# A change to a kernel

A Trainium2 kernel in raw Bass. Each change is traced through the code before it is run; then its result is given, and at the end why.

## The inputs

From the reference program:

~~~python
kernel_name = 'mk_xattn_seq_d1_seqx_r4_ef9d15'
~~~

The reference program's inputs, by name, type and shape:

~~~text
x: float32 [4, 512, 512]
ctx_2048: float32 [4, 64, 512]
L0_xattn_ln1_scale: float32 [512]
L0_xattn_ln1_offset: float32 [512]
L0_xattn_wq1: float32 [512, 2048]
L0_xattn_bq1: float32 [2048]
L0_xattn_wk1: float32 [512, 2048]
L0_xattn_bk1: float32 [2048]
L0_xattn_wv1: float32 [512, 2048]
L0_xattn_bv1: float32 [2048]
L0_xattn_wo1: float32 [2048, 512]
L0_xattn_bo1: float32 [512]
L0_xattn_bias_k1: float32 [1, 1, 16, 128]
L0_xattn_bias_v1: float32 [1, 1, 16, 128]
L0_xattn_ln2_scale: float32 [512]
L0_xattn_ln2_offset: float32 [512]
L0_xattn_wq2: float32 [512, 2048]
L0_xattn_bq2: float32 [2048]
L0_xattn_wk2: float32 [512, 2048]
L0_xattn_bk2: float32 [2048]
L0_xattn_wv2: float32 [512, 2048]
L0_xattn_bv2: float32 [2048]
L0_xattn_wo2: float32 [2048, 512]
L0_xattn_bo2: float32 [512]
L0_xattn_bias_k2: float32 [1, 1, 16, 128]
L0_xattn_bias_v2: float32 [1, 1, 16, 128]
L0_xattn_ln_mlp_scale: float32 [512]
L0_xattn_ln_mlp_offset: float32 [512]
L0_xattn_w_fc1: float32 [512, 2048]
L0_xattn_b_fc1: float32 [2048]
L0_xattn_w_fc2: float32 [2048, 512]
L0_xattn_b_fc2: float32 [512]
~~~

## The kernel

This version passes the check below. Parts that the changes do not touch are left out, as marked.

~~~python
import concourse.bass as bass
from concourse import mybir
from contextlib import ExitStack
F32 = mybir.dt.float32
F16 = mybir.dt.float16
U32 = mybir.dt.uint32
ALU = mybir.AluOpType
ACT = mybir.ActivationFunctionType
AX = mybir.AxisListType
RMAX = bass.bass_isa.ReduceOp.max
P = 128
B, Q, S, D, H, K, F = 4, 512, 64, 512, 16, 128, 2048
LAYERS = 2
C = D // P
TPB = Q // P
NT_ALL = B * TPB
HS = H * S
BS = B * S
J = HS // P
FC = F // P
# ... lines 21 to 31 stand in the diff
V_ALL = V_MLP + 2 * C + FC
def wait_past(eng, sem, count):
    if not isinstance(count, int) or count > 0:
# ... lines 35 to 41 stand in the diff
        def sem(name):
            return ctx.enter_context(nc.semaphore(name))
        store = sb("store", [P, (2 * MB + SPARE) * BLK])
# ... lines 45 to 54 left out
        vec = sb("vec", [P, V_ALL])
# ... lines 56 to 63 left out
        top = sb("top", [P, 2, H])
# ... lines 65 to 70 stand in the diff
        dn = sb("dn", [P, 16])
        UP_LN, UP_M, UP_VW, UP_W1, UP_W2, UP_G = 0, 3, 4, 5, 6, 7
        DN_L, DN_VW, DN_F1, DN_F2 = 8, 9, 10, 11
        bound = sb("bound", [P, 4])
        ring = [ring_or_ls[:, s] for s in range(2)]
# ... lines 76 to 78 left out
        halves = store[:].bitcast(F16)
# ... lines 80 to 84 left out
        pairs = [ctx.enter_context(nc.psum_tensor(f"pair{s}", [P, 2 * BLK], F32)) for s in range(2)]
        singles = [ctx.enter_context(nc.psum_tensor(f"single{s}", [P, 2 * BLK], F32)) for s in range(1)]
        ptp = singles[0]
        acc = ctx.enter_context(nc.psum_tensor("acc", [P, BLK], F32))
        ntp = ctx.enter_context(nc.psum_tensor("ntp", [P, BLK], F32))
# ... lines 90 to 99 stand in the diff
        s_acc0 = sem("s_acc0")
        s_dve = sem("s_dve")
        s_dve_loop = sem("s_dve_loop")
        s_lm = sem("s_lm")
        s_gm = sem("s_gm")
        s_up = sem("s_up")
        s_kv_mm = sem("s_kv_mm")
# ... lines 107 to 109 left out
        s_prep_mm = sem("s_prep_mm")
        s_prep = sem("s_prep")
        s_mag = sem("s_mag")
        s_crow = sem("s_crow")
        s_crow_mm = sem("s_crow_mm")
        s_crow_ok = sem("s_crow_ok")
        s_hi = sem("s_hi")
        s_lo = sem("s_lo")
# ... lines 118 to 126 left out
        s_L = sem("s_L")
# ... lines 128 to 138 left out
        s_tp = sem("s_tp")
        s_pt_hi = sem("s_pt_hi")
        s_pt = sem("s_pt")
        s_pv = sem("s_pv")
        s_xc = sem("s_xc")
        s_xr = sem("s_xr")
        s_fc1 = sem("s_fc1")
        s_gelu = sem("s_gelu")
        s_ghi = sem("s_ghi")
        s_g = sem("s_g")
        s_fc2 = sem("s_fc2")
        s_y = sem("s_y")
        s_passed = [sem(f"s_passed{e}") for e in range(3)]
        block = ctx.enter_context(nc.Block())
        def prep_use(l, phase, h):
            return 2 * H * l + H * phase + h
        def split_base(l, what):
# ... lines 156 to 205 stand in the diff
                sp.wait_ge(s_y, i + 1)
                alone(sp, s_passed[2])
                sp.dma_start(y_v[:, bass.ds(i, 1), :].squeeze(1), x[:, bass.ds(i, 1), :].squeeze(1)).then_inc(s_out, 16)
            sp.wait_ge(s_out, 16 * NT_ALL)
        @block.gpsimd
        def _(pool):
# ... lines 212 to 217 left out
                            pattern=[[-1, P]], channel_multiplier=1).then_inc(s_const, 1)
# ... lines 219 to 228 stand in the diff
                    g.tensor_tensor(hi, src, up[:, col:col + 1].to_broadcast([P, BLK]), ALU.mult).then_inc(s_hi, 1)
            def rstd_of(n):
                pool.wait_ge(s_mv, n + 1)
                alone(pool, s_passed[0])
                g.tensor_scalar(ve[:], mv[:, 1:2], EPS, 1.0, ALU.add, ALU.mult).then_inc(s_ve, 1)
                pool.wait_ge(s_ve, n + 1)
                g.tensor_tensor(rstd[:], ve[:], neg_half[:], ALU.pow).then_inc(s_rstd, 1)
            def split_h(n, hi, lo, moves=False):
                pool.wait_ge(s_h32, n + 1)
                alone(pool, s_passed[0])
                src = xh[:].rearrange("p (c q) -> p c q", c=C)
                if moves:
                    g.tensor_tensor(hi, src, ones[:].unsqueeze(1).to_broadcast([P, C, P]), ALU.mult).then_inc(s_hhi, 1)
                else:
                    g.tensor_scalar(hi, src, 1.0, 1.0, ALU.mult, ALU.mult).then_inc(s_hhi, 1)
                pool.wait_ge(s_hhi, n + 1)
                alone(pool, s_passed[0])
                g.tensor_tensor(lo, src, hi, ALU.subtract).then_inc(s_h, 1)
            def add_crow(n, tile, ready):
                pool.wait_ge(s_xh, n + 1)
                if ready > LAYERS:
                    pool.wait_ge(s_row, 16 * ready)
                else:
# ... lines 252 to 283 stand in the diff
                            rstd_of(base + n)
                        wait_past(pool, s_L, base + n - 1)
                        split_h(base + n, hT[:, t % 2, 0], hT[:, t % 2, 1])
                    if t == -1:
# ... lines 288 to 334 stand in the diff
            pool_batch(B - 1, False)
        @block.scalar
        def _(act):
# ... lines 338 to 351 left out
            def head_m(l, h, slot):
                n = H * l + h
                act.wait_ge(s_qkb_mm, n + 1)
                a.activation(qk_bias[:].rearrange("p (b n) -> p b n", b=B)[:, :, bass.ds(h * S, S)],
                             acc[:, 0:BS].rearrange("p (b s) -> p b s", b=B), ACT.Copy,
                             scale=QK_SCALE).then_inc(s_qkb, 1)
                act.wait_ge(s_prep_mm, prep_use(l, 0, h) + 1)
                a.activation(m_out[:, :, :, bass.ds(h * S, S)],
                             pairs[slot][:].rearrange("p (c b s) -> p c b s", c=C, b=B),
                             ACT.Copy).then_inc(s_prep, 1)
            def head_vw(l, h, hh, slot):
                act.wait_ge(s_prep_mm, prep_use(l, 1, h) + 1)
                for par in range(2):
                    src = pairs[slot][S * par:S * (par + 1), :].rearrange("p (g n) -> p g n", g=2)
                    last = a.activation(vw_out[S * slot:S * (slot + 1), par::2, hh, :], src, ACT.Copy)
                last.then_inc(s_prep, 1)
            def affine(n, vector):
                act.wait_ge(s_nt, n + 1)
                for c in range(C):
# ... lines 371 to 388 stand in the diff
                    for j in range(2):
                        head_kv(l, 1, 2 * r + j + 1, (j + 1) % 2)
                        head_vw(l, 2 * r + j, r, j)
# ... lines 392 to 397 left out
                def act_step(r, t):
                    if t >= 1:
                        n = base + 4 * r + t - 1
                        for k in range(2):
                            act.wait_ge(s_tp, 2 * n + k + 1)
                            wait_past(act, s_pv, n)
                            a.activation(pt[:, 0, k * BLK:(k + 1) * BLK], ptp[:, k * BLK:(k + 1) * BLK],
# ... lines 405 to 410 stand in the diff
                        act.wait_ge(s_top, n + 1)
# ... lines 412 to 417 stand in the diff
                    for j in range(4):
                        act_step(r, LOOP_T0 + j)
# ... lines 420 to 441 stand in the diff
            act_batch(B - 1, False)
        @block.vector
        def _(dve):
            v = nc.vector
            chained = [0]
            def link(instruction):
                chained[0] += 1
                instruction.then_inc(s_dve, 1)
                dve.wait_ge(s_dve, chained[0])
            def power(src, at, n=1):
                p_ap = dn[:, at:at + n]
                link(v.tensor_scalar(p_ap.bitcast(U32), src.bitcast(U32), EXP_MASK, None, ALU.bitwise_and))
                link(v.tensor_scalar(p_ap, p_ap, 2.0 ** -80, None, ALU.max))
                link(v.reciprocal(up[:, at:at + n], p_ap))
                link(v.tensor_scalar(up[:, at:at + n], up[:, at:at + n], TOP, None, ALU.mult))
                return v.tensor_scalar(p_ap, p_ap, 1.0 / TOP, None, ALU.mult)
# ... lines 458 to 473 left out
            link(power(bound[:, 0:3], UP_LN, 3))
# ... lines 475 to 487 stand in the diff
                    dve.wait_ge(s_xr, n - NT_ALL + 1)
                v.bn_stats(stats[:], x[:, bass.ds(tile, 1), :].squeeze(1)).then_inc(s_bn, 1)
# ... lines 490 to 499 stand in the diff
                                apply_absolute_value=True).then_inc(s_mag, 1)
# ... lines 501 to 511 stand in the diff
                v.tensor_scalar(dn[:, DN_L:DN_L + 1], dn[:, DN_L:DN_L + 1], 1.0, None,
                                ALU.mult).then_inc(s_up, 1)
# ... lines 514 to 526 stand in the diff
                if l == 0:
                    v_heads(0, 0)
                    with dve.Fori(1, H // 2 - 1) as r:
                        v_heads(r, r)
# ... lines 531 to 539 stand in the diff
                link(power(gm[:, 0:1], UP_VW))
# ... lines 541 to 547 stand in the diff
                def dve_step(r, t):
                    if t >= 1:
                        n = base + 4 * r + t - 1
                        for k in range(2):
# ... lines 552 to 563 stand in the diff
                        n = base + 4 * r + t + 1
# ... lines 565 to 572 left out
                        v.tensor_reduce(top[:, slot], heads, AX.X, ALU.max).then_inc(s_top0, 1)
                        dve.wait_ge(s_top0, n + 1)
# ... lines 575 to 587 stand in the diff
                        v.tensor_reduce(tot[:, slot], ls[slot].rearrange("p (h s) -> p h s", h=H), AX.X,
                                        ALU.add).then_inc(s_sum, 1)
                        dve.wait_ge(s_sum, n + 1)
                        dve.wait_ge(s_etop, n + 1)
                        v.tensor_tensor(tot[:, slot], tot[:, slot], etop[:, slot], ALU.add).then_inc(s_tot, 1)
                        dve.wait_ge(s_tot, n + 1)
# ... lines 594 to 599 stand in the diff
                    for j in range(4):
                        dve_step(r, LOOP_T0 + j)
# ... lines 602 to 642 stand in the diff
                    dve.wait_ge(s_xc, base + i + 1)
                    v.scalar_tensor_tensor(x[:, bass.ds(i, 1), :].squeeze(1), pairs[q // 2][:, (q % 2) * BLK:(q % 2 + 1) * BLK],
                                           dn[:, DN_F2:DN_F2 + 1], x[:, bass.ds(i, 1), :].squeeze(1), ALU.mult, ALU.add).then_inc(s_y, 1)
# ... lines 646 to 650 left out
        def _(pe):
# ... lines 652 to 664 stand in the diff
                if isinstance(h, int) and h == 0:
                    wait_past(pe, s_xr, NT_ALL * l)
# ... lines 667 to 680 stand in the diff
                last.then_inc(s_prep_mm, 1)
            def transposes(n):
                pe.wait_ge(s_xh, n + 1)
                wait_past(pe, s_h32, n)
                for c in range(C):
                    last = t_.transpose(ntp[:, c * P:(c + 1) * P], xh[:, c * P:(c + 1) * P], ident[:])
                last.then_inc(s_nt, 1)
            pe.wait_ge(s_const, 1)
            for l in range(LAYERS):
                base = NT_ALL * l
                uses = H * l
                pe.wait_ge(s_ctx, 16 * (l + 1))
# ... lines 693 to 715 stand in the diff
                pe.wait_ge(s_prep, prep_use(l + 1, 0, 0))
                def pe_step(r, t):
# ... lines 718 to 725 left out
                    if t + 1 < NT_ALL:
# ... lines 727 to 732 left out
                        for c in range(C):
                            for half, mhalf in ((0, 0), (0, 1), (1, 0)):
                                for g in range(2):
                                    at = (b * 2 * C + 2 * c + g) * 2 * BLK + mhalf * BLK
                                    last = t_.matmul(pairs[slot][:, g * BLK:(g + 1) * BLK], hT[:, slot, half, c, :],
                                                     halves[:, bass.ds(at, BLK)], start=(c == 0 and half + mhalf == 0),
                                                     stop=(c == C - 1 and half == 1))
# ... lines 740 to 745 stand in the diff
                        pe.wait_ge(s_pt, 2 * n + 2)
                        pe.wait_ge(s_lo, split_base(l, 1) + J * (b + 1))
                        pe.wait_ge(s_crow_ok, l + 1)
                        wait_past(pe, s_xr, n)
                        for j in range(J):
                            for half, vhalf in ((0, 0), (0, 1), (1, 0)):
                                at = (MB + b * J + j) * 2 * BLK + vhalf * BLK
# ... lines 753 to 758 stand in the diff
                    for j in range(4):
                        pe_step(r, LOOP_T0 + j)
# ... lines 761 to 774 stand in the diff
                    for whalf, half in ((0, 0), (0, 1), (1, 0)):
                        at = (f * 2 + whalf) * BLK + c * P
                        src = mlp_rows_at(b, half)[:, c, :]
# ... lines 778 to 780 left out
            def fc2(b, f):
                n = FC * b + f
                pe.wait_ge(s_g, n + 1)
                pe.wait_ge(s_lo, split_base(LAYERS, 0) + FC + f + 1)
                if f == 0:
# ... lines 786 to 792 stand in the diff
                last.then_inc(s_fc2, 1)
# ... lines 794 to 805 left out
def kernel(**inputs):
# ... lines 807 to 810 left out
    def by_chunk(v):
# ... lines 812 to 819 stand in the diff
            cols.append(by_chunk(w[name].reshape(-1)))
    for name in ("ln_mlp_scale", "ln_mlp_offset", "b_fc1"):
        cols.append(by_chunk(w[name]))
# ... lines 823 to 834 stand in the diff
    args = [nc.dram_tensor(k + "_dram", v.shape, F32, kind="ExternalInput").ap() for k, v in arrays.items()]
# ... lines 836 to 839 left out
~~~

## The check

Each version is built for the chip and then run in the instruction-level simulator with its race detector on. The run must end, and the outputs must be finite and agree with the reference within bounds. A version can fail by a data race, a semaphore race, a deadlock, NaN or inf, wrong values, a read of memory that it has not written, or a refusal by the build. The simulator fills memory that was never written with NaN and refuses most reads of bytes that still belong to an earlier tile.

## Change 1, to the kernel above

~~~diff
--- before.py
+++ after.py
@@ -21,11 +21,15 @@
 BLK = 512
 MB = B * C * HS // BLK
 SPARE = 2
+WPARTS = 4
+WB = FC // WPARTS
+W2_AT = MB + 6
 EPS = 1e-5
 QK_SCALE = float(K) ** -0.5
 TOP = 2.0 ** 14
 LN_MAX = 23.0
 EXP_MASK = 0x7F800000
+MLP_AHEAD = 4
 V_BQ, V_BK, V_BV, V_BIASK, V_BIASV, V_LNS, V_LNO = 0, H, 2 * H, 3 * H, 4 * H, 5 * H, 5 * H + C
 V_LAYER = 5 * H + 2 * C
 V_MLP = LAYERS * V_LAYER
@@ -35,7 +39,7 @@
         eng.wait_ge(sem, count)
 def alone(eng, passed):
     eng.sem_inc(passed, 1)
-def program(nc, x_d, ctx_d, wkq_d, wvo_d, vec_d, rows_d, w1_d, w2_d, y_d):
+def program(nc, x_d, ctx_d, w_d, vec_d, rows_d, w12_d, y_d):
     with ExitStack() as ctx:
         def sb(name, shape, dt=F32):
             return ctx.enter_context(nc.sbuf_tensor(name, shape, dt))
@@ -65,6 +69,7 @@
         etop = sb("etop", [P, 2, H])
         tot = sb("tot", [P, 2, H])
         mx = sb("mx", [P, 2, H])
+        mw = sb("mw", [P, 2 * WPARTS])
         lm = sb("lm", [P, 8])
         gm = sb("gm", [P, 8])
         up = sb("up", [P, 16])
@@ -90,10 +95,13 @@
         s_vec = sem("s_vec")
         s_x = [sem(f"s_x{b}") for b in range(B)]
         s_ctx = sem("s_ctx")
-        s_ring = [sem(f"s_ring{s}") for s in range(2)]
+        s_ring_a = [sem(f"s_ring_a{s}") for s in range(2)]
+        s_ring_b = [sem(f"s_ring_b{s}") for s in range(2)]
         s_row = sem("s_row")
-        s_w1 = sem("s_w1")
-        s_w2 = sem("s_w2")
+        s_wm = sem("s_wm")
+        s_wm_mag = sem("s_wm_mag")
+        s_w1 = [sem(f"s_w1_{n}") for n in range(WPARTS)]
+        s_w2 = [sem(f"s_w2_{n}") for n in range(WPARTS)]
         s_out = sem("s_out")
         s_ident0 = sem("s_ident0")
         s_const = sem("s_const")
@@ -156,50 +164,81 @@
             return 2 * MB * l + MB * what
         LOOP_T0, LOOP_STEPS = 2, NT_ALL - 4
         def mlp_rows_at(b, half):
-            at = (2 * MB + 2 * J * b + J + C * half) * BLK
+            slot = MB if isinstance(b, int) and b == 0 else FC + C * b
+            at = (2 * slot + C * half) * BLK
             return halves[:, bass.ds(at, C * Q)].rearrange("p (c t) -> p c t", c=C)
         def mlp_dst(b, half, q):
             return mlp_rows_at(b, half)[:, :, q * P:(q + 1) * P]
+        def mlp_block(k):
+            if k < FC:
+                return s_w1[k // WB], k, UP_W1
+            return s_w2[(k - FC) // WB], W2_AT + k - FC, UP_W2
+        def early_blocks(l, t):
+            parts = {14: range(0, 6), 15: range(6, 12), 16: range(12, FC + MLP_AHEAD)}
+            return parts.get(t, ()) if l == LAYERS - 1 else ()
+        def late_blocks(f):
+            return range(FC + MLP_AHEAD + f, min(FC + MLP_AHEAD + f + 1, 2 * FC))
+        def early_rows(l, t):
+            return {14: (0, 1), 15: (2,), 16: (3,)}.get(t, ()) if l == LAYERS - 1 else ()
         @block.sync
         def _(sp):
             sp.dma_start(vec[:], vec_d).then_inc(s_vec, 16)
             sp.dma_start(ctx_or_pt[:], ctx_d).then_inc(s_ctx, 16)
             x_v = x_d.rearrange("(i p) d -> p i d", p=P)
             y_v = y_d.rearrange("(i p) d -> p i d", p=P)
-            def load_weights(l, phase, h, slot, r):
-                wait_past(sp, s_prep_mm, prep_use(l, phase, h) - 1)
+            def load_a(l, u, slot):
+                wait_past(sp, s_kv_mm, 2 * H * l + u - 1)
                 alone(sp, s_passed[2])
-                src = (wkq_d, wvo_d)[phase][l, h]
-                sp.dma_start(ring[slot], src).then_inc(s_ring[slot], 16)
+                sp.dma_start(ring[slot][:, 0:D], w_d[l, u][:, 0:D]).then_inc(s_ring_a[slot], 16)
+            def load_b(l, u, slot, crow_too):
+                if crow_too:
+                    sp.wait_ge(s_crow, H * l + u - H - 1)
+                    alone(sp, s_passed[2])
+                wait_past(sp, s_prep_mm, 2 * H * l + u - 1)
+                alone(sp, s_passed[2])
+                sp.dma_start(ring[slot][:, D:2 * D], w_d[l, u][:, D:2 * D]).then_inc(s_ring_b[slot], 16)
             for l in range(LAYERS):
                 if l:
                     sp.wait_ge(s_tp, 2 * (NT_ALL * l - 1))
-                    load_weights(l, 0, 0, 0, 0)
+                    load_a(l, 0, 0)
+                    sp.wait_ge(s_tp, 2 * NT_ALL * l)
+                    load_a(l, 1, 1)
                     sp.wait_ge(s_pv, NT_ALL * l)
                     sp.dma_start(ctx_or_pt[:], ctx_d).then_inc(s_ctx, 16)
-                    load_weights(l, 0, 1, 1, 0)
                 else:
-                    load_weights(l, 0, 0, 0, 0)
-                    load_weights(l, 0, 1, 1, 0)
+                    load_a(l, 0, 0)
+                    load_a(l, 1, 1)
+                load_b(l, 0, 0, False)
+                load_a(l, 2, 0)
+                load_b(l, 1, 1, False)
+                if l == 0:
                     for b in range(B):
                         sp.dma_start(x[:, b * TPB:(b + 1) * TPB, :],
                                      x_v[:, b * TPB:(b + 1) * TPB, :]).then_inc(s_x[b], 16)
                 sp.wait_ge(s_acc0, l + 1)
                 sp.dma_start(crow[0:1, :], rows_d[l:l + 1, :]).then_inc(s_row, 16)
+                load_a(l, 3, 1)
                 with sp.Fori(1, H // 2) as r:
                     for j in range(2):
-                        load_weights(l, 0, 2 * r + j, j, r)
-                load_weights(l, 1, 0, 0, 0)
-                load_weights(l, 1, 1, 1, 0)
-                with sp.Fori(1, H // 2) as r:
+                        load_b(l, 2 * r + j, j, False)
+                        load_a(l, 2 * r + j + 2, j)
+                for u in (H, H + 1):
+                    load_b(l, u, u % 2, False)
+                    load_a(l, u + 2, u % 2)
+                with sp.Fori(H // 2 + 1, H - 1) as r:
                     for j in range(2):
-                        sp.wait_ge(s_crow, H * l + 2 * r + j - 1)
-                        alone(sp, s_passed[2])
-                        load_weights(l, 1, 2 * r + j, j, r)
+                        load_b(l, 2 * r + j, j, True)
+                        load_a(l, 2 * r + j + 2, j)
+                for u in (2 * H - 2, 2 * H - 1):
+                    load_b(l, u, u % 2, True)
             sp.wait_ge(s_L, NT_ALL * LAYERS - TPB)
-            sp.dma_start(store[:, SPARE * BLK:(SPARE + FC) * BLK], w1_d).then_inc(s_w1, 16)
-            sp.wait_ge(s_L, NT_ALL * LAYERS)
-            sp.dma_start(store[:, (SPARE + FC) * BLK:(SPARE + 2 * FC) * BLK], w2_d).then_inc(s_w2, 16)
+            for n in range(WPARTS):
+                at = (SPARE + n * WB) * BLK
+                sp.dma_start(store[:, at:at + WB * BLK], w12_d[:, n * WB * BLK:(n + 1) * WB * BLK]).then_inc(s_w1[n], 16)
+            sp.wait_ge(s_pv, NT_ALL * LAYERS - TPB)
+            for n in range(WPARTS):
+                at = (W2_AT + SPARE + n * WB) * BLK
+                sp.dma_start(store[:, at:at + WB * BLK], w12_d[:, (FC + n * WB) * BLK:(FC + (n + 1) * WB) * BLK]).then_inc(s_w2[n], 16)
             sp.wait_ge(s_xc, NT_ALL * LAYERS)
             sp.dma_start(crow[:], rows_d[LAYERS:LAYERS + 1, :].to_broadcast([P, D])).then_inc(s_row, 16)
             with sp.Fori(0, NT_ALL) as i:
@@ -219,10 +258,10 @@
             def all_max(n, count, cols=1):
                 pool.wait_ge(s_lm, count)
                 g.partition_all_reduce(gm[:, 0:cols], lm[:, 0:cols], P, RMAX).then_inc(s_gm, 1)
-            def split_hi(base, k, col):
-                wait_past(pool, s_lo, base + k - 1)
-                hi, src = halves[:, bass.ds(k * 2 * BLK, BLK)], store[:, bass.ds((k + SPARE) * BLK, BLK)]
-                if isinstance(k, int):
+            def split_hi(count, slot, col):
+                wait_past(pool, s_lo, count - 1)
+                hi, src = halves[:, bass.ds(slot * 2 * BLK, BLK)], store[:, bass.ds((slot + SPARE) * BLK, BLK)]
+                if isinstance(slot, int):
                     g.tensor_scalar(hi, src, up[:, col:col + 1], 1.0, ALU.mult, ALU.mult).then_inc(s_hi, 1)
                 else:
                     alone(pool, s_passed[0])
@@ -252,32 +291,44 @@
                     pool.wait_ge(s_crow_ok, ready)
                 alone(pool, s_passed[0])
                 g.tensor_tensor(x[:, bass.ds(tile, 1), :].squeeze(1), x[:, bass.ds(tile, 1), :].squeeze(1), crow[:], ALU.add).then_inc(s_xc, 1)
+            def mlp_rows(b, q, part=None):
+                n = NT_ALL * LAYERS + TPB * b + q
+                if part in (None, 0):
+                    rstd_of(n)
+                if part in (None, 2):
+                    split_h(n, mlp_dst(b, 0, q), mlp_dst(b, 1, q), not isinstance(b, int))
+                if part == 3 or part is None and q < TPB - 1:
+                    add_crow(n, TPB * b + q, LAYERS + 1)
+            def mlp_split(k):
+                landed, slot, col = mlp_block(k)
+                pool.wait_ge(landed, 16)
+                split_hi(split_base(LAYERS, 0) + k, slot, col)
             for l in range(LAYERS):
                 base = NT_ALL * l
                 wait_past(pool, s_xc, NT_ALL * l)
                 g.memset(crow[:], 0.0).then_inc(s_acc0, 1)
                 if l == 0:
                     all_max(6, 1, cols=6)
-                all_max(1, 2 + 2 * l)
+                all_max(1, 2 + 2 * l, cols=1 if l else 4)
                 pool.wait_ge(s_up, 2 + 2 * l)
                 for k in range(4):
-                    split_hi(split_base(l, 0), k, UP_M)
+                    split_hi(split_base(l, 0) + k, k, UP_M)
                 with pool.Fori(1, H // 2 - 1) as r:
                     for k in range(4):
-                        split_hi(split_base(l, 0), 4 * r + k, UP_M)
+                        split_hi(split_base(l, 0) + 4 * r + k, 4 * r + k, UP_M)
                 rstd_of(base)
                 split_h(base, hT[:, 0, 0], hT[:, 0, 1])
                 for k in range(MB - 4, MB):
-                    split_hi(split_base(l, 0), k, UP_M)
+                    split_hi(split_base(l, 0) + k, k, UP_M)
                 rstd_of(base + 1)
                 all_max(1, 3 + 2 * l)
                 pool.wait_ge(s_up, 3 + 2 * l)
                 for k in range(MB, MB + J):
-                    split_hi(split_base(l, 0), k, UP_VW)
-                def pool_step(r, t, slot_t):
+                    split_hi(split_base(l, 0) + k, k, UP_VW)
+                def pool_step(r, t):
                     if LOOP_T0 <= t < LOOP_T0 + LOOP_STEPS:
                         for k in range(2):
-                            split_hi(split_base(l, 0), MB + J + 8 * r + 2 * (t - LOOP_T0) + k, UP_VW)
+                            split_hi(split_base(l, 0) + MB + J + 8 * r + 2 * (t - LOOP_T0) + k, MB + J + 8 * r + 2 * (t - LOOP_T0) + k, UP_VW)
                     if t + 2 < NT_ALL:
                         n = 4 * r + t + 2
                         if t + 2 > 1:
@@ -288,47 +339,40 @@
                         add_crow(base, 0, l + 1)
                     if t + 2 < NT_ALL:
                         add_crow(base + 4 * r + t + 2, 4 * r + t + 2, l + 1)
+                    for q in early_rows(l, t)[:1]:
+                        mlp_rows(0, q)
                     if t + 1 < NT_ALL:
                         n = base + 4 * r + t + 1
                         pool.wait_ge(s_rc, n + 1)
                         v = ls[(t + 1) % 2].rearrange("p (h s) -> p h s", h=H)
                         g.tensor_tensor(v, v, tot[:, (t + 1) % 2, :].unsqueeze(2).to_broadcast([P, H, S]),
                                         ALU.mult).then_inc(s_prob, 1)
+                    for k in early_blocks(l, t):
+                        mlp_split(k)
+                    for q in early_rows(l, t)[1:]:
+                        mlp_rows(0, q)
                 for t in (-1, 0, 1):
-                    pool_step(0, t, t)
+                    pool_step(0, t)
                 with pool.Fori(0, LOOP_STEPS // 4) as r:
                     for j in range(4):
-                        pool_step(r, LOOP_T0 + j, j)
+                        pool_step(r, LOOP_T0 + j)
                 for t in (14, 15, 16):
-                    pool_step(0, t, t)
-            base = NT_ALL * LAYERS
-            def mlp_rows(b, q):
-                n = base + TPB * b + q
-                rstd_of(n)
-                split_h(n, mlp_dst(b, 0, q), mlp_dst(b, 1, q), not isinstance(b, int))
-                add_crow(n, TPB * b + q, LAYERS + 1)
-            all_max(1, 2 + 2 * LAYERS, cols=2)
-            pool.wait_ge(s_up, 2 + 2 * LAYERS)
-            for q in range(TPB):
-                mlp_rows(0, q)
-            for k in range(FC):
-                split_hi(split_base(LAYERS, 0), k, UP_W1)
-            all_max(1, 3 + 2 * LAYERS)
-            pool.wait_ge(s_up, 3 + 2 * LAYERS)
-            for k in range(FC):
-                split_hi(split_base(LAYERS, 0), FC + k, UP_W2)
+                    pool_step(0, t)
             def pool_batch(b, more):
                 for f in range(FC):
                     n = FC * b + f
-                    if more and f % 4 == 1:
-                        mlp_rows(b + 1, f // 4)
+                    if more and f % 4 == 0:
+                        mlp_rows(b + 1, f // 4, 0)
+                    wait_past(pool, s_fc2, n - 1)
                     pool.wait_ge(s_gelu, n + 1)
-                    if f >= 2 or not isinstance(b, int) or b > 0:
-                        if isinstance(b, int) or f >= 2:
-                            pool.wait_ge(s_fc2, n - 1)
                     alone(pool, s_passed[0])
                     g.tensor_scalar(gh[:, f % 2, 0], g32[:, f % 2], up[:, UP_G:UP_G + 1], 1.0,
                                     ALU.mult, ALU.mult).then_inc(s_ghi, 1)
+                    if isinstance(b, int) and b == 0 and f + MLP_AHEAD < 2 * FC:
+                        for k in late_blocks(f):
+                            mlp_split(k)
+                    if more and f % 4 >= 2:
+                        mlp_rows(b + 1, f // 4, f % 4)
             pool_batch(0, True)
             with pool.Fori(1, B - 1) as b:
                 pool_batch(b, True)
@@ -371,18 +415,28 @@
                     last = a.activation(xh[:, c * P:(c + 1) * P], ntp[:, c * P:(c + 1) * P], ACT.Identity,
                                         scale=lnv[:, vector, c:c + 1], bias=lnv[:, vector, C + c:C + c + 1])
                 last.then_inc(s_h32, 1)
+            def look_at(l, n):
+                if l:
+                    return
+                wait_past(act, s_wm, 16 * n)
+                at = (SPARE + MB) * BLK + n * (WB * BLK)
+                src = w12_d[:, bass.ds(n * (WB * BLK), WB * BLK)]
+                act.dma_start(store[:, bass.ds(at, WB * BLK)], src).then_inc(s_wm, 16)
             for l in range(LAYERS):
                 base = NT_ALL * l
                 head_kv(l, 0, 0, 0)
                 for h in range(2):
                     head_kv(l, 0, h + 1, (h + 1) % 2)
                     head_m(l, h, h % 2)
+                look_at(l, 0)
                 with act.Fori(1, H // 2 - 1) as r:
                     for j in range(2):
                         head_kv(l, 0, 2 * r + j + 1, (j + 1) % 2)
                         head_m(l, 2 * r + j, j)
+                    look_at(l, r)
                 head_kv(l, 0, H - 1, 1)
                 head_m(l, H - 2, 0)
+                look_at(l, H // 2 - 1)
                 head_kv(l, 1, 0, 0)
                 head_m(l, H - 1, 1)
                 with act.Fori(0, H // 2 - 1) as r:
@@ -405,6 +459,8 @@
                                          ACT.Copy).then_inc(s_pt_hi, 1)
                     if t + 2 < NT_ALL:
                         affine(base + 4 * r + t + 2, l)
+                    for q in early_rows(l, t)[:1]:
+                        affine(NT_ALL * LAYERS + q, LAYERS)
                     if t + 1 < NT_ALL:
                         n = base + 4 * r + t + 1
                         slot = (t + 1) % 2
@@ -412,6 +468,8 @@
                         a.activation(etop[:, slot], top[:, slot], ACT.Exp, scale=-1.0).then_inc(s_etop, 1)
                         act.wait_ge(s_sub, n + 1)
                         a.activation(ls[slot], ls[slot], ACT.Exp).then_inc(s_exp, 1)
+                    for q in early_rows(l, t)[1:]:
+                        affine(NT_ALL * LAYERS + q, LAYERS)
                 for t in (-1, 0, 1):
                     act_step(0, t)
                 with act.Fori(0, LOOP_STEPS // 4) as r:
@@ -420,22 +478,16 @@
                 for t in (14, 15, 16):
                     act_step(0, t)
             base = NT_ALL * LAYERS
-            for q in range(TPB):
-                affine(base + q, LAYERS)
             def act_batch(b, more):
                 for f in range(FC):
                     n = FC * b + f
-                    if more and f % 4 == 1:
+                    if more and f % 4 == 2:
                         affine(base + TPB * (b + 1) + f // 4, LAYERS)
                     act.wait_ge(s_fc1, n + 1)
-                    if isinstance(b, int):
-                        wait_past(act, s_g, n - 1)
-                    else:
-                        act.wait_ge(s_g, n - 1)
+                    wait_past(act, s_g, n - 1)
                     o = V_MLP + 2 * C + f
                     a.activation(g32[:, f % 2], ptp[:, (f % 2) * BLK:(f % 2 + 1) * BLK], ACT.Gelu,
                                  scale=dn[:, DN_F1:DN_F1 + 1], bias=vec[:, o:o + 1]).then_inc(s_gelu, 1)
-            act.wait_ge(s_up, 2 + 2 * LAYERS)
             act_batch(0, True)
             with act.Fori(1, B - 1) as b:
                 act_batch(b, True)
@@ -475,13 +527,17 @@
             for n, o in enumerate(ln_at):
                 last = v.tensor_scalar(lnv[:, n], vec[:, o:o + 2 * C], up[:, UP_LN + n:UP_LN + n + 1], None, ALU.mult)
             last.then_inc(s_up, 1)
-            def split_lo(base, k, src_col):
-                dve.wait_ge(s_hi, base + k + 1)
-                v.scalar_tensor_tensor(halves[:, bass.ds(k * 2 * BLK + BLK, BLK)],
-                                       store[:, bass.ds((k + SPARE) * BLK, BLK)],
-                                       up[:, src_col:src_col + 1], halves[:, bass.ds(k * 2 * BLK, BLK)],
+            def split_lo(count, slot, col):
+                dve.wait_ge(s_hi, count + 1)
+                v.scalar_tensor_tensor(halves[:, bass.ds(slot * 2 * BLK + BLK, BLK)],
+                                       store[:, bass.ds((slot + SPARE) * BLK, BLK)], up[:, col:col + 1],
+                                       halves[:, bass.ds(slot * 2 * BLK, BLK)],
                                        ALU.mult, ALU.subtract).then_inc(s_lo, 1)
-            def norm_rows(n, tile, loaded=None):
+            def mlp_split(k):
+                landed, slot, col = mlp_block(k)
+                dve.wait_ge(landed, 16)
+                split_lo(split_base(LAYERS, 0) + k, slot, col)
+            def row_stats(n, tile, loaded=None):
                 if loaded is not None:
                     dve.wait_ge(loaded, 16)
                 else:
@@ -490,10 +546,15 @@
                 dve.wait_ge(s_bn, n + 1)
                 alone(dve, s_passed[1])
                 v.bn_aggr(mv[:], stats[:]).then_inc(s_mv, 1)
+            def norm_rows(n, tile):
                 dve.wait_ge(s_rstd, n + 1)
                 wait_past(dve, s_h, n)
                 v.tensor_scalar(xh[:], x[:, bass.ds(tile, 1), :].squeeze(1), mv[:, 0:1], rstd[:, 0:1], ALU.subtract,
                                 ALU.mult).then_inc(s_xh, 1)
+            def look_at(n):
+                dve.wait_ge(s_wm, 16 * (n + 1))
+                v.tensor_reduce(mw[:, bass.ds(n, 1)], store[:, bass.ds((SPARE + MB) * BLK + n * (WB * BLK), WB * BLK)],
+                                AX.X, ALU.max, apply_absolute_value=True).then_inc(s_wm_mag, 1)
             def head_mag(l, h):
                 dve.wait_ge(s_prep, prep_use(l, 0, h) + 1)
                 v.tensor_reduce(mx[:, 0, bass.ds(h, 1)], m_cols[:, :, bass.ds(h * S, S)], AX.XY, ALU.max,
@@ -501,11 +562,34 @@
             for l in range(LAYERS):
                 base = NT_ALL * l
                 mags = (H + J) * l
-                with dve.Fori(0, H) as h:
-                    head_mag(l, h)
+                if l == 0:
+                    for h in range(2):
+                        head_mag(l, h)
+                    with dve.Fori(1, H // 2) as r:
+                        look_at(r - 1)
+                        for j in range(2):
+                            head_mag(l, 2 * r + j)
+                    look_at(H // 2 - 1)
+                    dve.wait_ge(s_wm_mag, 2 * WPARTS)
+                    v.tensor_reduce(lm[:, 1:2], mw[:, 0:WPARTS], AX.X, ALU.max)
+                    v.tensor_reduce(lm[:, 2:3], vec[:, V_MLP + 2 * C:V_ALL], AX.X, ALU.max, apply_absolute_value=True)
+                    v.tensor_reduce(lm[:, 3:4], mw[:, WPARTS:2 * WPARTS], AX.X, ALU.max)
+                else:
+                    with dve.Fori(0, H) as h:
+                        head_mag(l, h)
                 dve.wait_ge(s_mag, mags + H)
                 v.tensor_reduce(lm[:, 0:1], mx[:, 0, :], AX.X, ALU.max).then_inc(s_lm, 1)
                 dve.wait_ge(s_gm, 2 + 2 * l)
+                if l == 0:
+                    link(power(gm[:, 1:2], UP_W1))
+                    link(power(gm[:, 3:4], UP_W2))
+                    link(v.tensor_scalar(bound[:, 3:4], gm[:, 1:2], bound[:, 2:3], float(D), ALU.mult, ALU.mult))
+                    link(v.tensor_tensor(bound[:, 3:4], bound[:, 3:4], gm[:, 2:3], ALU.add))
+                    link(power(bound[:, 3:4], UP_G))
+                    link(v.tensor_tensor(dn[:, DN_F1:DN_F1 + 1], dn[:, UP_W1:UP_W1 + 1],
+                                         dn[:, UP_LN + LAYERS:UP_LN + LAYERS + 1], ALU.mult))
+                    link(v.tensor_tensor(dn[:, DN_F2:DN_F2 + 1], dn[:, UP_W2:UP_W2 + 1], dn[:, UP_G:UP_G + 1],
+                                         ALU.mult))
                 link(power(gm[:, 0:1], UP_M))
                 link(v.tensor_scalar(dn[:, DN_L:DN_L + 1], dn[:, UP_M:UP_M + 1], dn[:, UP_LN + l:UP_LN + l + 1],
                                      QK_SCALE, ALU.mult, ALU.mult))
@@ -514,13 +598,13 @@
                 dve.wait_ge(s_row, 16 * (l + 1))
                 def v_heads(r, e):
                     for j in range(2):
-                        dve.wait_ge(s_ring[j], 16 * (H * l + H // 2 + r + 1))
+                        dve.wait_ge(s_ring_b[j], 16 * (H * l + H // 2 + r + 1))
                         wait_past(dve, s_crow, H * l + 2 * r + j)
                         o = l * V_LAYER + V_BIASV
                         v.scalar_tensor_tensor(crow[:], ring[j][:, D:2 * D], vec[:, bass.ds(2 * r + (o + j), 1)],
                                                crow[:], ALU.mult, ALU.add).then_inc(s_crow, 1)
                         for k in range(2):
-                            split_lo(split_base(l, 0), 4 * r + 2 * j + k, UP_M)
+                            split_lo(split_base(l, 0) + 4 * r + 2 * j + k, 4 * r + 2 * j + k, UP_M)
                     dve.wait_ge(s_prep, prep_use(l, 1, 2 * r + 1) + 1)
                     v.tensor_reduce(mx[:, 1, bass.ds(r, 1)], vw_out[:, :, r, :], AX.XY, ALU.max,
                                     apply_absolute_value=True).then_inc(s_mag, 1)
@@ -531,9 +615,11 @@
                 else:
                     with dve.Fori(0, H // 2 - 1) as r:
                         v_heads(r, r)
-                norm_rows(base, 0, s_x[0] if l == 0 else None)
+                row_stats(base, 0, s_x[0] if l == 0 else None)
+                norm_rows(base, 0)
                 v_heads(H // 2 - 1, 0)
-                norm_rows(base + 1, 1, s_x[0] if l == 0 else None)
+                row_stats(base + 1, 1, s_x[0] if l == 0 else None)
+                norm_rows(base + 1, 1)
                 dve.wait_ge(s_mag, mags + H + J)
                 v.tensor_reduce(lm[:, 0:1], mx[:, 1, 0:J], AX.X, ALU.max).then_inc(s_lm, 1)
                 dve.wait_ge(s_gm, 3 + 2 * l)
@@ -541,7 +627,7 @@
                 v.tensor_scalar(dn[:, DN_VW:DN_VW + 1], dn[:, UP_VW:UP_VW + 1], 1.0 / TOP, None,
                                 ALU.mult).then_inc(s_up, 1)
                 for k in range(MB, MB + J):
-                    split_lo(split_base(l, 0), k, UP_VW)
+                    split_lo(split_base(l, 0) + k, k, UP_VW)
                 if l == 0:
                     for b in range(1, B):
                         dve.wait_ge(s_x[b], 16)
@@ -552,12 +638,16 @@
                             dve.wait_ge(s_pt_hi, 2 * n + k + 1)
                             v.tensor_tensor(pt[:, 1, k * BLK:(k + 1) * BLK], ptp[:, k * BLK:(k + 1) * BLK],
                                             pt[:, 0, k * BLK:(k + 1) * BLK], ALU.subtract).then_inc(s_pt, 1)
+                    rows = [(NT_ALL * LAYERS + q, q) for q in early_rows(l, t)]
+                    if t + 2 < NT_ALL:
+                        rows = [(base + 4 * r + t + 2, 4 * r + t + 2)]
+                    if t >= 0 and rows:
+                        row_stats(*rows[0], s_x[0] if l == 0 else None)
                     if LOOP_T0 <= t < LOOP_T0 + LOOP_STEPS:
                         for k in range(2):
-                            split_lo(split_base(l, 0), MB + J + 8 * r + 2 * (t - LOOP_T0) + k, UP_VW)
-                    if 2 <= t + 2 < NT_ALL:
-                        i = 4 * r + t + 2
-                        norm_rows(base + i, i, s_x[0] if l == 0 else None)
+                            split_lo(split_base(l, 0) + MB + J + 8 * r + 2 * (t - LOOP_T0) + k, MB + J + 8 * r + 2 * (t - LOOP_T0) + k, UP_VW)
+                    if t >= 0 and rows:
+                        norm_rows(*rows[0])
                     slot = (t + 1) % 2
                     tops = top[:, slot].unsqueeze(2).to_broadcast([P, H, S])
                     if t + 1 < NT_ALL:
@@ -575,13 +665,6 @@
                         v.tensor_scalar(top[:, slot], top[:, slot], 0.0, None, ALU.max).then_inc(s_top, 1)
                         dve.wait_ge(s_top, n + 1)
                         v.tensor_tensor(heads, heads, tops, ALU.subtract).then_inc(s_sub, 1)
-                    if t >= 1:
-                        m = base + 4 * r + t - 1
-                        i = 4 * r + t - 1
-                        dve.wait_ge(s_pv, m + 1)
-                        dve.wait_ge(s_xc, m + 1)
-                        v.scalar_tensor_tensor(x[:, bass.ds(i, 1), :].squeeze(1), acc[:], dn[:, DN_VW:DN_VW + 1], x[:, bass.ds(i, 1), :].squeeze(1),
-                                               ALU.mult, ALU.add).then_inc(s_xr, 1)
                     if t + 1 < NT_ALL:
                         n = base + 4 * r + t + 1
                         dve.wait_ge(s_exp, n + 1)
@@ -594,6 +677,18 @@
                         v.tensor_scalar(tot[:, slot], tot[:, slot], 1.0 / TOP, None, ALU.mult).then_inc(s_tot2, 1)
                         dve.wait_ge(s_tot2, n + 1)
                         v.reciprocal(tot[:, slot], tot[:, slot]).then_inc(s_rc, 1)
+                    for k in early_blocks(l, t):
+                        mlp_split(k)
+                    for row in rows[1:]:
+                        row_stats(*row)
+                        norm_rows(*row)
+                    if t >= 1:
+                        m = base + 4 * r + t - 1
+                        i = 4 * r + t - 1
+                        dve.wait_ge(s_pv, m + 1)
+                        dve.wait_ge(s_xc, m + 1)
+                        v.scalar_tensor_tensor(x[:, bass.ds(i, 1), :].squeeze(1), acc[:], dn[:, DN_VW:DN_VW + 1], x[:, bass.ds(i, 1), :].squeeze(1),
+                                               ALU.mult, ALU.add).then_inc(s_xr, 1)
                 for t in (-1, 0, 1):
                     dve_step(0, t)
                 with dve.Fori(0, LOOP_STEPS // 4) as r:
@@ -602,41 +697,20 @@
                 for t in (14, 15, 16):
                     dve_step(0, t)
             base = NT_ALL * LAYERS
-            dve.wait_ge(s_w1, 16)
-            v.tensor_reduce(lm[:, 1:2], vec[:, V_MLP + 2 * C:V_ALL], AX.X, ALU.max, apply_absolute_value=True)
-            v.tensor_reduce(lm[:, 0:1], store[:, SPARE * BLK:(SPARE + FC) * BLK], AX.X, ALU.max,
-                            apply_absolute_value=True).then_inc(s_lm, 1)
-            dve.wait_ge(s_gm, 2 + 2 * LAYERS)
-            link(power(gm[:, 0:1], UP_W1))
-            link(v.tensor_scalar(bound[:, 3:4], gm[:, 0:1], bound[:, 2:3], float(D), ALU.mult, ALU.mult))
-            link(v.tensor_tensor(bound[:, 3:4], bound[:, 3:4], gm[:, 1:2], ALU.add))
-            link(power(bound[:, 3:4], UP_G))
-            v.tensor_tensor(dn[:, DN_F1:DN_F1 + 1], dn[:, UP_W1:UP_W1 + 1],
-                            dn[:, UP_LN + LAYERS:UP_LN + LAYERS + 1], ALU.mult).then_inc(s_up, 1)
-            for q in range(TPB):
-                norm_rows(base + q, q)
-            with dve.Fori(0, FC // 4) as r:
-                for k in range(4):
-                    split_lo(split_base(LAYERS, 0), 4 * r + k, UP_W1)
-            dve.wait_ge(s_w2, 16)
-            v.tensor_reduce(lm[:, 0:1], store[:, (SPARE + FC) * BLK:(SPARE + 2 * FC) * BLK], AX.X, ALU.max,
-                            apply_absolute_value=True).then_inc(s_lm, 1)
-            dve.wait_ge(s_gm, 3 + 2 * LAYERS)
-            link(power(gm[:, 0:1], UP_W2))
-            v.tensor_tensor(dn[:, DN_F2:DN_F2 + 1], dn[:, UP_W2:UP_W2 + 1], dn[:, UP_G:UP_G + 1],
-                            ALU.mult).then_inc(s_up, 1)
-            with dve.Fori(0, FC // 4) as r:
-                for k in range(4):
-                    split_lo(split_base(LAYERS, 0), FC + 4 * r + k, UP_W2)
             def dve_batch(b, more):
                 for f in range(FC):
                     n = FC * b + f
-                    if more and f % 4 == 1:
-                        q = f // 4
-                        norm_rows(base + TPB * (b + 1) + q, TPB * (b + 1) + q)
+                    row = (base + TPB * (b + 1) + f // 4, TPB * (b + 1) + f // 4)
+                    if more and f % 4 == 0:
+                        row_stats(*row)
                     dve.wait_ge(s_ghi, n + 1)
                     v.scalar_tensor_tensor(gh[:, f % 2, 1], g32[:, f % 2], up[:, UP_G:UP_G + 1], gh[:, f % 2, 0],
                                            ALU.mult, ALU.subtract).then_inc(s_g, 1)
+                    if isinstance(b, int) and b == 0:
+                        for k in late_blocks(f):
+                            mlp_split(k)
+                    if more and f % 4 == 0:
+                        norm_rows(*row)
                 for q in range(TPB):
                     i = TPB * b + q
                     dve.wait_ge(s_fc2, FC * (b + 1))
@@ -652,13 +726,13 @@
             t_ = nc.tensor
             def head_kv(l, phase, h, slot, slot_uses):
                 u = prep_use(l, phase, h)
-                pe.wait_ge(s_ring[slot], 16 * slot_uses)
+                pe.wait_ge(s_ring_a[slot], 16 * slot_uses)
                 wait_past(pe, s_kv, u - 1)
                 for c in range(C):
                     last = t_.matmul(ptp[:, slot * BLK:slot * BLK + BS], ring[slot][:, c * P:(c + 1) * P],
                                      cT[:, c, :], start=(c == 0), stop=(c == C - 1))
                 last.then_inc(s_kv_mm, 1)
-            def head_m(l, h, slot):
+            def head_m(l, h, slot, slot_uses):
                 u = prep_use(l, 0, h)
                 pe.wait_ge(s_kv, u + 1)
                 wait_past(pe, s_qkb, H * l + h)
@@ -667,14 +741,16 @@
                 t_.matmul(acc[:, 0:BS], bq_now[:, slot:slot + 1].to_broadcast([P, P]), kv[:, slot],
                           start=True, stop=True).then_inc(s_qkb_mm, 1)
                 wait_past(pe, s_prep, u - 1)
+                pe.wait_ge(s_ring_b[slot], 16 * slot_uses)
                 for c in range(C):
                     last = t_.matmul(pairs[slot][:, c * BS:(c + 1) * BS], ring[slot][:, D + c * P:D + (c + 1) * P],
                                      kv[:, slot], start=True, stop=True)
                 last.then_inc(s_prep_mm, 1)
-            def head_vw(l, h, slot):
+            def head_vw(l, h, slot, slot_uses):
                 u = prep_use(l, 1, h)
                 pe.wait_ge(s_kv, u + 1)
                 pe.wait_ge(s_prep, u - 1)
+                pe.wait_ge(s_ring_b[slot], 16 * slot_uses)
                 for g in range(2):
                     last = t_.matmul(pairs[slot][:, g * BLK:(g + 1) * BLK], kv[:, slot, g * P:(g + 1) * P],
                                      ring[slot][:, D:2 * D], start=True, stop=True)
@@ -693,23 +769,23 @@
                 head_kv(l, 0, 0, 0, uses + 1)
                 for h in range(2):
                     head_kv(l, 0, h + 1, (h + 1) % 2, uses + (h + 1) // 2 + 1)
-                    head_m(l, h, h % 2)
+                    head_m(l, h, h % 2, uses + 1)
                 with pe.Fori(1, H // 2 - 1) as r:
                     for j in range(2):
                         head_kv(l, 0, 2 * r + j + 1, (j + 1) % 2, uses + r + (j + 1) // 2 + 1)
-                        head_m(l, 2 * r + j, j)
+                        head_m(l, 2 * r + j, j, uses + r + 1)
                 head_kv(l, 0, H - 1, 1, uses + H // 2)
-                head_m(l, H - 2, 0)
+                head_m(l, H - 2, 0, uses + H // 2)
                 head_kv(l, 1, 0, 0, uses + H // 2 + 1)
-                head_m(l, H - 1, 1)
+                head_m(l, H - 1, 1, uses + H // 2)
                 with pe.Fori(0, H // 2 - 1) as r:
                     for j in range(2):
                         head_kv(l, 1, 2 * r + j + 1, (j + 1) % 2, uses + H // 2 + r + (j + 1) // 2 + 1)
-                        head_vw(l, 2 * r + j, j)
+                        head_vw(l, 2 * r + j, j, uses + H // 2 + r + 1)
                 transposes(base)
                 head_kv(l, 1, H - 1, 1, uses + H)
-                head_vw(l, H - 2, 0)
-                head_vw(l, H - 1, 1)
+                head_vw(l, H - 2, 0, uses + H)
+                head_vw(l, H - 1, 1, uses + H)
                 pe.wait_ge(s_crow, H * (l + 1))
                 pe.wait_ge(s_qkb, H * (l + 1))
                 t_.matmul(acc[:], ones[:], crow[:], start=True, stop=True).then_inc(s_crow_mm, 1)
@@ -740,6 +816,8 @@
                         last.then_inc(s_L, 1)
                     if t + 2 < NT_ALL:
                         transposes(base + 4 * r + t + 2)
+                    for q in early_rows(l, t)[:1]:
+                        transposes(NT_ALL * LAYERS + q)
                     if t >= 1:
                         n = base + 4 * r + t - 1
                         b = r + (t - 1) // 4
@@ -753,6 +831,8 @@
                                 last = t_.matmul(acc[:], pt[:, half, j * P:(j + 1) * P], halves[:, bass.ds(at, BLK)],
                                                  start=(j == 0 and half + vhalf == 0), stop=(j == J - 1 and half == 1))
                         last.then_inc(s_pv, 1)
+                    for q in early_rows(l, t)[1:]:
+                        transposes(NT_ALL * LAYERS + q)
                 for t in (-1, 0, 1):
                     pe_step(0, t)
                 with pe.Fori(0, LOOP_STEPS // 4) as r:
@@ -761,14 +841,9 @@
                 for t in (14, 15, 16):
                     pe_step(0, t)
             base = NT_ALL * LAYERS
-            for q in range(TPB):
-                transposes(base + q)
             def fc1(b, f):
                 n = FC * b + f
-                if isinstance(b, int):
-                    wait_past(pe, s_gelu, n - 1)
-                else:
-                    pe.wait_ge(s_gelu, n - 1)
+                wait_past(pe, s_gelu, n - 1)
                 pe.wait_ge(s_lo, split_base(LAYERS, 0) + f + 1)
                 pe.wait_ge(s_h, base + TPB * (b + 1))
                 for c in range(C):
@@ -786,7 +861,7 @@
                     wait_past(pe, s_y, TPB * b)
                 for q in range(TPB):
                     for half, whalf in ((0, 0), (0, 1), (1, 0)):
-                        at = ((FC + f) * 2 + whalf) * BLK
+                        at = ((W2_AT + f) * 2 + whalf) * BLK
                         last = t_.matmul(pairs[q // 2][:, (q % 2) * BLK:(q % 2 + 1) * BLK],
                                          gh[:, f % 2, half, q * P:(q + 1) * P], halves[:, bass.ds(at, BLK)],
                                          start=(f == 0 and half + whalf == 0), stop=(f == FC - 1 and half == 1))
@@ -812,8 +887,9 @@
         return v.reshape(-1, P).T
     def heads_in(m):
         return m.reshape(C, P, H, K).transpose(2, 1, 0, 3).reshape(H, P, C * K)
-    wkq = np.stack([np.concatenate([heads_in(w[f"wk{i}"]), w[f"wq{i}"].T.reshape(H, K, D)], axis=2) for i in (1, 2)])
-    wvo = np.stack([np.concatenate([heads_in(w[f"wv{i}"]), w[f"wo{i}"].reshape(H, K, D)], axis=2) for i in (1, 2)])
+    weights = np.stack([np.concatenate([
+        np.concatenate([heads_in(w[f"wk{i}"]), w[f"wq{i}"].T.reshape(H, K, D)], axis=2),
+        np.concatenate([heads_in(w[f"wv{i}"]), w[f"wo{i}"].reshape(H, K, D)], axis=2)]) for i in (1, 2)])
     cols = []
     for i in (1, 2):
         for name in (f"bq{i}", f"bk{i}", f"bv{i}", f"bias_k{i}", f"bias_v{i}", f"ln{i}_scale", f"ln{i}_offset"):
@@ -823,12 +899,11 @@
     arrays = {
         "x": w["x"].reshape(B * Q, D),
         "ctxT": w["ctx_2048"].reshape(BS, C, P).transpose(2, 1, 0).reshape(P, C * BS),
-        "wkq": wkq,
-        "wvo": wvo,
+        "weights": weights,
         "vectors": np.concatenate(cols, axis=1),
         "rows": np.stack([w["bo1"], w["bo2"], w["b_fc2"]]),
-        "w1": w["w_fc1"].reshape(C, P, FC, P).transpose(1, 2, 0, 3).reshape(P, FC * D),
-        "w2": w["w_fc2"].reshape(FC, P, D).transpose(1, 0, 2).reshape(P, FC * D),
+        "w12": np.concatenate([w["w_fc1"].reshape(C, P, FC, P).transpose(1, 2, 0, 3).reshape(P, FC * D),
+                               w["w_fc2"].reshape(FC, P, D).transpose(1, 0, 2).reshape(P, FC * D)], axis=1),
     }
     arrays = {k: np.ascontiguousarray(v) for k, v in arrays.items()}
     nc = bacc.Bacc("TRN2", target_bir_lowering=False, num_devices=1)
~~~

### Trace

1. Hunks in order.
- Constants: WPARTS=4, WB=16/4=4, W2_AT=32+6=38, MLP_AHEAD=4.
- Arguments merge into `w_d` and `w12_d`. New `mw` [P, 8].
- Semaphores: `s_ring_a/b`, `s_wm`, `s_wm_mag`, lists `s_w1`, `s_w2`.
- Helpers: `mlp_rows_at` moves; `mlp_block`, `early_blocks`, `late_blocks`, `early_rows` are new.
- SP: ring loads split into halves a and b; MLP weights land in parts.
- Pool: `split_hi` takes count and slot; `mlp_rows` gains `part`; the MLP prologue goes into steps 14 to 16 and `pool_batch`.
- ACT: `look_at` DMAs into `store`; `affine` moves early.
- DVE: `row_stats`/`norm_rows` split, `look_at`, scales computed in layer 0, residual moved later in the step, prologue removed.
- PE: ring_b waits, early `transposes`, W2_AT in `fc2`.
- Host arrays are merged.

2. Space and layout. `store` has 2*32+2 = 66 blocks of 512 fp32. A half slot k lies over block k; its raw source is block k+2. `mw` adds 32 bytes per partition. W1 raw occupies blocks 2..17 and its slots are 0..15. W2 raw occupies 40..55 and its slots are 38..53. Batch-0 MLP rows take slots 32..35; batches 1 to 3 take 20..23, 24..27 and 28..31. These sets are mutually disjoint, apart from raw blocks that their own later splits consume.

3. Is W1 landed over live data? `sp.wait_ge(s_L, NT_ALL * LAYERS - TPB)` is 28, so layer 1 batches 0..2 have finished L, and these read slots 0..23. Blocks 2..17 lie inside. For W2, `s_pv` at 28 frees vw slots 32..55, which contain blocks 40..55. Both close.

4. Ring halves. `load_a` for unit u waits `s_kv_mm` ≥ u-1, the count at which unit u-2 has finished with that half. `load_b` waits `s_prep_mm` ≥ u-1 in the same way, and with `crow_too` also `s_crow` ≥ u-17: for u=18 this is 1, meaning head 0's half has been read by DVE. `uses + H // 2 + r + 1` on PE for phase 1, r=0, asks 16*9 on slot 0, and unit 16 is that slot's ninth load. The counts agree.

5. Scales. `lm[:, 1:4]` is written before the DVE instruction that increments `s_lm`, and Pool's `all_max(..., cols=1 if l else 4)` reads four columns in layer 0. `power(gm[:, 1:2], UP_W1)` and `power(gm[:, 3:4], UP_W2)` follow `s_gm` ≥ 2. The `s_up` sequence remains 1, then 2 and 3, then 4 and 5. ACT's dropped wait on `s_up` is covered: `fc1` waits `s_lo`, which DVE raises after writing DN_F1.

6. `look_at` on the vw area. Block n covers 34+4n..37+4n, for n 0..7. `head_vw` for hh=0 writes slots 32, 40, 48, 56, which are blocks 34, 42, 50, 58; block 58 belongs to n=6. ACT's own `wait_past(act, s_wm, 16 * n)` at n=7 asks 112, so DMA 6 has landed. Does anything make ACT wait for DVE's reduce of n=6? `s_wm_mag` is awaited only by DVE, and units 16 and 17 have no `crow_too`. Later heads are ordered through `s_crow`. The printed lines give no edge for heads 0 and 1, though `head_kv` on ACT is left out. DVE takes n=6 before `head_mag` of head 14, so in time it may well precede. This remains a possible race.

7. Early rows, ordering. At t=14 DVE's rows are tiles 0 and 1; `row_stats` waits `s_xr` ≥ 17, the layer 1 residual of tile 0, done long before. Pool's `mlp_rows(0, 0)` waits `s_row` ≥ 48. SP issues that DMA after `s_xc` ≥ 32. Pool reaches 32 at t=13, since t=-1 adds tiles 0 and 1, and t=0..13 add 2..15. SP's earlier waits (`s_L` 28, `s_pv` 28) need only PE steps up to 12. No cycle here.

8. `s_xc` in the MLP stage. The increment sits in `add_crow`. In `mlp_rows` it is called under `part == 3 or part is None and q < TPB - 1`. Python reads this as part == 3, or (part is None and q < 3). Batch 0 is called with no part: q=0 and q=1 at t=14, q=2 at t=15, q=3 at t=16. So tiles 0, 1, 2 are added and tile 3 is skipped. Is tile 3 picked up elsewhere? `pool_batch` calls `mlp_rows(b + 1, ...)` only, with parts 0, 2 and 3: part 3 comes at f=3, 7, 11, 15, once per q, for batches 1..3. `pool_batch(B - 1, False)` adds none. No other call with n=35 remains; the old loop `for q in range(TPB): mlp_rows(0, q)` is deleted.

9. Counting: 32 from the layers, 3 from batch 0, 12 from batches 1 to 3, total 47. DVE ends each tile with `dve.wait_ge(s_xc, base + i + 1)`, base 32. For i=3 it asks 36, which tile 4's add supplies, so tile 3 leaves without `b_fc2`. For i=7 it asks 40, met by tile 8's add in Pool's batch 1. For i=11 it asks 44, met by tile 12's add. For i=15 it asks 48, and the total stops at 47. DVE waits for ever; `s_y` stays at 15 of the MLP tiles, SP's `sp.wait_ge(s_y, i + 1)` at i=15 never passes, and the run cannot end.

10. Other loops. `late_blocks(f)` gives k=20+f for f=0..11, finishing 20..31. `fc2(0, f)` asks `s_lo` 16+f+1 blocks, satisfied by 20 early ones plus one per f. `fc1` asks all four rows of a batch through `s_h`; row 3 is split although its crow is not added. These hold.

11. Weighing. The missing fourth increment of batch 0 is certain on every schedule: 48 is awaited and 47 is the most. The wrong bias of tile 3 would show only in a run that ended. The step 6 overlap comes earlier, but rests on an absent edge with lines unseen. The forecast is a hang at the last output tile, with a race report as the lesser possibility.

Verdict before the run: it deadlocks (chance of passing: 3 in 100).

### Result

The version failed with a data race.

~~~text
RaceCondition: Single-core race (core 0)
WRITE(store) without proper synchronization with prior op READ(store) which is DVE instruction #19, but this WRITE is only synchronized with DVE instructions through #16.
Prior Instruction I-3015 : DVE TensorReduce out=[dt.float32@mw_set:R[DVE_tmp_3028][[8, 128], [1, 1]]] in=[dt.float32@store_set:R[DVE_tmp_3024][[33792, 128], [1, 2048]]] op=AluOpType.max axis=AxisListType.X apply_absolute_value=True  update:S[s_wm_mag]++1
Current Instruction I-2147 : ACT Activation out=[dt.float32@store_set:R[Activation_tmp_2145][[33792, 64], [8192, 2], [1, 512]]] in=[dt.float32@pair0_set:[[1024, 64], [1, 1024]], 0, 1, 0] func=ActivationFunctionType.Copy 
~~~

## Trying a fix

Step 6 found the race: I-2147 is ACT's `head_vw` copy from pair0 into `store`; I-3015 is DVE's `look_at` reduce, #19, while ACT is synchronized only through #16. ACT needs `s_wm_mag` at 8 before phase 1. Steps 8 and 9's missing add is mended too.

~~~diff
--- before.py
+++ after.py
@@ -298,5 +298,5 @@
                 if part in (None, 2):
                     split_h(n, mlp_dst(b, 0, q), mlp_dst(b, 1, q), not isinstance(b, int))
-                if part == 3 or part is None and q < TPB - 1:
+                if part in (None, 3):
                     add_crow(n, TPB * b + q, LAYERS + 1)
             def mlp_split(k):
@@ -440,4 +440,5 @@
                 head_kv(l, 1, 0, 0)
                 head_m(l, H - 1, 1)
+                act.wait_ge(s_wm_mag, 2 * WPARTS)
                 with act.Fori(0, H // 2 - 1) as r:
                     for j in range(2):
~~~

All eight reduces, and so their DMAs, precede the first `head_vw` write. No cycle arises: the reduces need only DMAs that ACT issued earlier and `head_mag` results of `head_m`, already issued. In layer 1 the wait is already met. The second edit gives tile 3 its add, raising `s_xc` from 47 to 48. Other races in the new early MLP steps, or an ordering in left-out lines, remain the main risk. Chance of passing: 77 in 100.

The patched version passed the check.

The run confirms that the two edits together pass the check; neither was run alone, and the patched version was not run on a chip. The new wait cures the race. It holds back the first copies to `vw_out` until part 7 is reduced too, though heads with hh 0 to 3 touch only parts 0, 2, 4 and 6. By the printed waits a count of 7 there would be enough: heads 2 and up already follow all eight reduces, through `s_crow`, the wait in `load_b` and `s_ring_b`. That version was not run.

## Why change 1 failed

The rule, from the Trainium skill's architecture overview, is that engines run in parallel and only semaphores order them. Before the change no weights were parked in the vw area, and DVE read it only after waiting on `s_prep` for ACT's copies. On a chip, an ACT that overtook DVE would let W1 or W2 maxima be taken over vw data and give wrong scales. No chip was run.

The second edit's rule: each count that a wait asks for needs an increment on some path.

The trace in hindsight. Step 6 found the pair and the missing edge, then left it as "a possible race" because DVE's reduce "may well precede" in time. Likely timing is no ordering, and the check has a race detector. The access comes in layer 0, long before the last MLP tile, so step 11 should have ranked it first.

Step 6 asks only about n=6. Its own blocks 34, 42 and 50 lie in parts 0, 2 and 4, but DVE reduces the parts in order, so n=6 is the last that head 0's copies need.

Steps 8 and 9 recount correctly: 32 + 3 + 12 = 47 increments of `s_xc` against a wait for 48. The failing run stopped at the race and did not reach this. The patched version makes the fourth add through `if part in (None, 3):`, and it passed.

To carry over. When a change parks new data in a buffer that a later phase writes, check that the write is ordered after the reader's completion, by a wait on its semaphore or through a chain of waits, and not just after the load. An edge that begins only at a later head leaves the first heads unordered, and likely timing does not close it.
